# A change to a kernel

A Trainium2 kernel in raw Bass for eight cores. Each change is traced through the code before it is run; then its result is given, and at the end why.

## The inputs

From the reference program:

~~~python
kernel_name = 'mk_adaln_d1_jaxref_1024_45a2c3'
~~~

The reference program's inputs, by name, type and shape, before any split over the cores:

~~~text
L0_attn_X: float32 [8, 2048, 1024]
L0_attn_Wq: float32 [1024, 1024]
L0_attn_Wk: float32 [1024, 1024]
L0_attn_Wv: float32 [1024, 1024]
L0_attn_W_G: float32 [1024, 1024]
L0_attn_W_O: float32 [1024, 1024]
L0_ffn_W1: float32 [1024, 4096]
L0_ffn_b1: float32 [4096]
L0_ffn_quantum_phases: float32 [4096]
L0_ffn_quantum_weights_real: float32 [4096]
L0_ffn_quantum_weights_imag: float32 [4096]
L0_ffn_W2: float32 [4096, 1024]
L0_ffn_b2: float32 [1024]
L0_c: float32 [8, 1024]
L0_wmod: float32 [1024, 6144]
~~~

## The kernel

This version passes the check below. Parts that the changes do not touch are left out, as marked.

~~~python
import numpy as np
import ml_dtypes
from contextlib import ExitStack
import concourse.bass as bass
import concourse.mybir as mybir
from concourse.bass_utils import run_bass_kernel_spmd
F32 = mybir.dt.float32
BF16 = mybir.dt.bfloat16
AF = mybir.ActivationFunctionType
ALU = mybir.AluOpType
AX = mybir.AxisListType
S, D, H, DH = 2048, 1024, 8, 128
# ... lines 13 to 38 left out
MODSEG = {"sa": 0, "ca": 1, "ga": 2, "sb": 3, "cb": 4, "gb": 5}
COLUMN = {key: i for i, key in enumerate([(nm, k) for nm in ("ga", "sb", "cb", "gb") for k in range(8)])}
def stream_table():
    slot, nth, behind = [], [], {}
    count, last = [0] * 8, [None] * 8
    for i in range(len(STREAM)):
# ... lines 45 to 47 left out
        if last[s] is not None:
            behind[i] = last[s]
        count[s] += 1
        last[s] = i
    return slot, nth, behind
def row_slot_table():
    place = {}
    for k in range(8):
        place[("ga", k)] = k
        place[("wo", k)] = k if k < 4 else k + 4
    for nm in ("sb", "cb"):
        for k in range(8):
            place[(nm, k)] = (0, 1, 8, 9)[k % 4]
    for k in range(8):
        place[("gb", k)] = (2, 3, 0, 1)[k % 4]
    table, count = {}, [0] * 12
    for key, slot in place.items():
        table[key] = (slot, count[slot])
        count[slot] += 1
    return table
def xres_table():
# ... lines 69 to 80 stand in the diff
    first = len(order)
    for t in range(NT):
        for j in range(16 if t > 0 else 0):
            order.append(("vg", t, j))
        for s in range(8):
            n = 8 * t + s
            order.append(("q", n))
            order.append(("k", n))
            if t > 0:
                order.append(("wo", t - 1, s))
            if t == 0:
                order += [("hT", 1, dk) for dk in HT_STEP[s]]
    for fk in range(32):
        order.append(("w1", 0, fk))
        if 10 <= fk < 18:
            order.append(("wo", 3, fk - 10))
    wide = order.index(("wo", 3, 7)) + 1
    for t in range(NT):
        if t > 0:
            order += [("w1", t, fk) for fk in range(32)]
        if t == 0:
            order += [("w2", 0, m) for m in range(8)]
        else:
            for m in range(8):
                order.append(("w2", t, m))
    table, count = {}, [0] * 8
    for i, key in enumerate(order):
        b = i % 8 if i < first else (i - first) % 3 if i < wide else (i - wide + 3) % 8
# ... lines 109 to 111 left out
def build_program():
    nc = bass.Bass("TRN2", target_bir_lowering=False)
    X_h = nc.dram_tensor("L0_attn_X", [S, D], F32, kind="ExternalInput").ap()
# ... lines 115 to 118 left out
    Wo_h = nc.dram_tensor("L0_attn_W_O", [D, D], F32, kind="ExternalInput").ap()
# ... lines 120 to 124 left out
    wmT_h = nc.dram_tensor("wmod_T", [6 * D, D], F32, kind="ExternalInput").ap()
# ... lines 126 to 129 left out
    x2_h = nc.dram_tensor("x2_scratch", [S, D], F32).ap()
    out_h = nc.dram_tensor("OUT", [S, D], F32, kind="ExternalOutput").ap()
# ... lines 132 to 145 left out
    w2 = [at("w2q0", 81920, [128, 8, 1024], BF16), at("w2q1", 114688, [128, 8, 1024], BF16),
# ... lines 147 to 176 left out
    xres = [at(f"xres{i}", 188416 + 2048 * i if i < 3 else 192512 + 2048 * i, [128, 512]) for i in range(5)]
    quant = at("quant", 188416, [128, 6, 96])
    gb = at("gb", 194560, [128, 1024])
# ... lines 180 to 218 left out
    xr_of, xr_nth = xres_table()
    banks, order = bank_table()
    with ExitStack() as ctx:
        def sem(name):
            return ctx.enter_context(nc.semaphore(name))
        psum = [ctx.enter_context(nc.psum_tensor(f"pb{i}", [128, 512], F32)) for i in range(8)]
# ... lines 225 to 255 left out
        s_v = sem("s_dve_chain")
# ... lines 257 to 266 left out
        s_wqk = [sem(f"s_wqk_head{h}_loaded") for h in range(8)]
        s_w1 = [sem(f"s_w1q{q}_loaded") for q in range(4)]
        s_w2 = [sem(f"s_w2q{q}_loaded") for q in range(4)]
        s_sc = sem("s_scores_mm")
        s_ktp = sem("s_kT_mm")
        s_mask = sem("s_scores_masked")
        s_ktm = sem("s_kT_copied")
        s_kv = sem("s_kv_mm")
        s_m3 = sem("s_m123_ready")
        s_m4 = sem("s_m4_ready")
        s_mb = sem("s_mb_cast")
        s_mp = sem("s_mp_cast")
        s_av = sem("s_av_mm")
        s_gsq = sem("s_gn_squares")
        s_gstd = sem("s_gn_std")
        s_gated = sem("s_gated_ready")
        s_xl = [sem(f"s_xres{i}_loaded") for i in range(5)]
        s_st = [sem(f"s_xres{i}_stored") for i in range(5)]
        s_nmr = sem("s_ln_offset_ready")
        s_l2v = sem("s_ln2_var_ready")
        s_l2s = sem("s_ln2_std_ready")
# ... lines 288 to 293 stand in the diff
        s_gtr = [sem(f"s_gated{i}_transposed") for i in range(3)]
        s_h2 = sem("s_h_modulated_in_place")
        def wait_full(eng, key):
            b, u = banks[key]
            eng.wait_ge(s_full[b], u + 1)
        def wait_copied(eng, key):
            b, u = banks[key]
            eng.wait_ge(s_free[b], u + 1)
        def bank(key):
            return psum[banks[key][0]]
        def sem_full(key):
            return s_full[banks[key][0]]
        def sem_copied(key):
            return s_free[banks[key][0]]
        with nc.Block("blk") as blk:
            @blk.sync
            def _(sync):
                def stored(n):
                    sync.wait_ge(s_st[xr_of[n]], 16 * (xr_nth[n] + 1))
                def issue(key):
                    kind, k = key
                    i = ITEM[key]
                    dst = slots[slot_of[i]]
                    if kind in MODSEG:
                        src = wmT_h[MODSEG[kind] * 1024 + k * 128:MODSEG[kind] * 1024 + (k + 1) * 128, :]
                    elif kind == "x":
                        src = X_h[k * 128:(k + 1) * 128, :]
                    else:
                        for e in (2 * k, 2 * k + 1):
                            stored(e)
                        src = x2_h[k * 128:(k + 1) * 128, :]
                    if i in behind:
                        sync.wait_ge(s_cons, behind[i] + 1)
                    sync.dma_start(dst[:, :], src).then_inc(s_ld[slot_of[i]], 16)
                def res_load(n):
                    e = n % 32
                    rows, cs = slice((e // 2) * 128, (e // 2 + 1) * 128), slice((e % 2) * 512, (e % 2 + 1) * 512)
                    if n >= 32:
                        stored(e)
                        src = x2_h[rows, cs]
                    else:
                        src = X_h[rows, cs]
                    sync.dma_start(xres[xr_of[n]][:, :], src).then_inc(s_xl[xr_of[n]], 16)
                def res_store(n):
                    e = n % 32
                    rows, cs = slice((e // 2) * 128, (e // 2 + 1) * 128), slice((e % 2) * 512, (e % 2 + 1) * 512)
# ... lines 340 to 342 left out
                    else:
                        sync.wait_ge(s_outr, e + 1)
                        dst = out_h[rows, cs]
                    sync.dma_start(dst, xres[xr_of[n]][:, :]).then_inc(s_st[xr_of[n]], 16)
# ... lines 347 to 358 left out
                def transposed(tt):
                    for c in range(4):
                        last = ("x", 4 * tt + c) if tt < 4 else ("x2", 4 * (tt - 4) + c)
                        sync.wait_ge(s_cons, ITEM[last] + 1)
# ... lines 363 to 414 left out
                for g in range(8):
                    if g >= 2:
                        gated_transposed(14 + g)
                    res_store(8 + g)
                    if g % 2 == 0:
                        issue(("x2", g // 2))
                for n in (22, 23):
                    gated_transposed(n)
                wait_full(sync, ("k", 23))
                transposed(4)
                for g in range(8):
                    if g >= 2:
                        gated_transposed(22 + g)
                    res_store(16 + g)
                    if g % 2 == 0:
                        issue(("x2", 4 + g // 2))
                for n in (30, 31):
                    gated_transposed(n)
                for g in range(8):
                    res_store(24 + g)
                for t in range(NT):
# ... lines 436 to 448 stand in the diff
                    for dst, src in ((wq, Wq_h), (wk, Wk_h)):
                        gpsimd.dma_start(dst[:, h, :, :], src[h * 128:(h + 1) * 128, :]
                                         ).then_inc(s_wqk[h], 16)
                def centre_right(k):
                    gpsimd.wait_ge(s_vm, k + 1)
                    gpsimd.tensor_tensor(wv[:, k, 512:1024].rearrange("p (h d) -> p h d", h=4),
                                         wvf[k][:, 512:1024].rearrange("p (h d) -> p h d", h=4),
                                         vmean[:, k, 4:8].unsqueeze(2).to_broadcast([128, 4, 128]),
                                         ALU.add).then_inc(s_wvp, 1)
                def row_load(nm, k):
                    slot, _ = row_of[(nm, k)]
                    if nm in MODSEG:
                        src = wmT_h[MODSEG[nm] * 1024 + k * 128:MODSEG[nm] * 1024 + (k + 1) * 128, :]
                    else:
                        src = Wo_h[k * 128:(k + 1) * 128, :]
                    gpsimd.dma_start(rows[slot][:, :], src).then_inc(s_lr[slot], 16)
                def summed(nm, k):
                    gpsimd.wait_ge(s_col, COLUMN[(nm, k)] + 1)
                def w1_block(q, dk):
                    gpsimd.dma_start(w1[q][:, dk, :],
                                     W1_h[dk * 128:(dk + 1) * 128, q * 1024:(q + 1) * 1024]
                                     ).then_inc(s_w1[q], 16)
                def w2_block(q, f):
                    fk = 8 * q + f
                    gpsimd.dma_start(w2[q][:, f, :], W2_h[fk * 128:(fk + 1) * 128, :]).then_inc(s_w2[q], 16)
# ... lines 474 to 506 left out
                for k in range(2):
                    gpsimd.wait_ge(s_wod, WO_ORDER.index(k) + 1)
# ... lines 509 to 513 left out
                for k in range(2, 4):
                    row_load("sb", k)
                for k in range(4, 8):
                    summed("sb", k - 4)
                    row_load("sb", k)
                for k in range(8):
                    if k == 2:
                        hpre_free(3)
                    summed("sb" if k < 4 else "cb", k + 4 if k < 4 else k - 4)
                    row_load("cb", k)
                wait_full(gpsimd, ("wo", 1, 7))
                for k in range(2):
                    row_load("gb", k)
                for k in range(2, 4):
                    summed("cb", k + 2)
                    row_load("gb", k)
                for k in range(4, 8):
                    summed("gb", k - 4)
                    row_load("gb", k)
                for dk in range(8):
                    wait_full(gpsimd, ("vg", 3, 7 + dk))
# ... lines 535 to 542 stand in the diff
                gpsimd.wait_ge(s_gated, 32)
                for f in range(8):
                    wait_full(gpsimd, ("w1", 0, f + 8))
                    w2_block(0, f)
                for n in (28, 29):
                    gpsimd.wait_ge(s_st[xr_of[n]], 16 * (xr_nth[n] + 1))
                wait_copied(gpsimd, ("wo", 3, 6))
                gpsimd.dma_start(gbb2[:, :], b2_h.to_broadcast([128, D])).then_inc(s_b2, 16)
                gpsimd.wait_ge(s_cons, ITEM[("x2", 7)] + 1)
                for f in range(8):
                    wait_full(gpsimd, ("w1", 0, f + 16))
                    w2_block(1, f)
                wait_full(gpsimd, ("wo", 3, 7))
                for f in range(8):
                    wait_full(gpsimd, ("w1", 0, f + 24))
                    w2_block(2, f)
                for f in range(8):
                    w2_block(3, f)
            @blk.tensor
            def _(tensor):
                pos = [0]
# ... lines 564 to 570 left out
                def transposes_h(tt, dk):
# ... lines 572 to 574 left out
                    for c in range(4):
                        mm = tensor.matmul(p[:, c * 128:(c + 1) * 128], hpre[:, c, dk * 128:(dk + 1) * 128],
                                           id_bf[:, :], start=True, stop=True)
                    mm.then_inc(sem_full(("hT", tt, dk)), 1)
                def first_transposes():
                    p = [take(("hT", 0, dk)) for dk in range(8)]
                    for c in range(4):
                        tensor.wait_ge(s_x0n, c + 1)
                        for dk in range(8):
                            mm = tensor.matmul(p[dk][:, c * 128:(c + 1) * 128],
                                               hpre[:, c, dk * 128:(dk + 1) * 128],
                                               id_bf[:, :], start=True, stop=True)
                            if c == 3:
                                mm.then_inc(sem_full(("hT", 0, dk)), 1)
                def first_g():
                    p = [take(("vg", 0, j)) for j in range(8)]
                    for dk in range(8):
                        tensor.wait_ge(s_hc, dk + 1)
                        tensor.wait_ge(s_wg[dk], 16)
                        for j in range(8):
                            _, half, c = vg_kind(0, j)
                            tensor.matmul(p[j][:, :], hT1[:, dk, c * 128:(c + 1) * 128],
                                          wg[:, dk, half * 512:(half + 1) * 512], start=(dk == 0), stop=False)
                    for dk in range(6):
                        tensor.wait_ge(s_sab, dk + 1)
                        for j in range(8):
                            half = vg_kind(0, j)[1]
                            tensor.matmul(p[j][:, :], sa_b[:, dk, :], wg[:, dk, half * 512:(half + 1) * 512],
                                          start=False, stop=False)
                    tensor.wait_ge(s_sab, 8)
                    for j in range(8):
                        half = vg_kind(0, j)[1]
                        for dk in (6, 7):
                            mm = tensor.matmul(p[j][:, :], sa_b[:, dk, :], wg[:, dk, half * 512:(half + 1) * 512],
                                               start=False, stop=(dk == 7))
                        mm.then_inc(sem_full(("vg", 0, j)), 1)
                def first_v():
                    p = {}
                    for dk in range(8):
# ... lines 614 to 619 left out
                        for j in range(8, 16):
                            _, half, c = vg_kind(0, j)
                            if dk == 0:
                                p[j] = take(("vg", 0, j))
                            mm = tensor.matmul(p[j][:, :], hT0[:, dk, c * 128:(c + 1) * 128],
                                               wv[:, dk, half * 512:(half + 1) * 512],
                                               start=(dk == 0), stop=(dk == 7))
                            if dk == 7:
                                mm.then_inc(sem_full(("vg", 0, j)), 1)
                def gate_rows(i):
# ... lines 630 to 633 left out
                    for half in range(2):
                        tensor.matmul(psum[3 + half][:, :], ones[:, :], diag[i][:, 4 * half:4 * half + 4, :],
                                      start=True, stop=True).then_inc(s_rowf, 1)
                def vg(t, j):
                    w, half, c = vg_kind(t, j)
                    p = take(("vg", t, j))
                    wt = wv if w == "v" else wg
                    for dk in range(8):
# ... lines 642 to 646 left out
                        mm = tensor.matmul(p[:, :], hT_of(t)[:, dk, c * 128:(c + 1) * 128],
                                           wt[:, dk, half * 512:(half + 1) * 512],
                                           start=(dk == 0), stop=(dk == 7))
                    mm.then_inc(sem_full(("vg", t, j)), 1)
                def proj(name, wt, n):
# ... lines 652 to 655 left out
                    for dk in range(8):
                        mm = tensor.matmul(p[:, :], wt[:, h, dk, :], hT_of(t)[:, dk, :],
                                           start=(dk == 0), stop=(dk == 7))
                    mm.then_inc(sem_full((name, n)), 1)
                def skt(n):
# ... lines 661 to 670 left out
                    for c in range(4):
                        mm = tensor.matmul(psum[3][:, c * 128:(c + 1) * 128], k[:, c, :], q[:, c, :],
                                           start=True, stop=True)
                    mm.then_inc(s_sc, 1)
                    if n > 0:
                        tensor.wait_ge(s_ktm, n)
                    for c in range(4):
                        mm = tensor.matmul(psum[4][:, c * 128:(c + 1) * 128], k[:, c, :], id_bf[:, :],
                                           start=True, stop=True)
                    mm.then_inc(s_ktp, 1)
                moved = [0]
                def gt(n):
                    tensor.wait_ge(s_gated, n + 1)
                    if moved[0] > 0:
                        tensor.wait_ge(s_gtc, moved[0])
                    moved[0] += 1
                    last = min(n + 2, 8 * (n // 8) + (6 if n % 8 == 4 else 7))
                    if n < 24:
                        tensor.wait_ge(s_m4, last + 1)
                    else:
                        tensor.wait_ge(s_m3, last + 1)
                    for c in range(4):
                        mm = tensor.matmul(psum[5][:, c * 128:(c + 1) * 128], gated[n % 3][:, c, :], id_bf[:, :],
                                           start=True, stop=True)
                    mm.then_inc(s_gtp, 1)
                def kv(n):
# ... lines 697 to 708 left out
                    for c in range(4 if n < 24 else 3):
                        mm = tensor.matmul(psum[5][:, c * 128:(c + 1) * 128], ktm[n % 2][:, c, :],
                                           v_sb[:, c, h * 128:(h + 1) * 128], start=True, stop=True)
                    mm.then_inc(s_kv, 1)
                def av(n):
# ... lines 714 to 721 left out
                    for c in range(4):
                        out = p[:, c * 128:(c + 1) * 128]
                        cross = t > 0 or c > 0
                        mm = tensor.matmul(out, abuf[n % 2][:, c, :], v_sb[:, c, h * 128:(h + 1) * 128],
                                           start=True, stop=not cross)
                        if cross:
                            st = mp[:, h, :] if c == 0 else mb[:, c - 1, :]
                            mm = tensor.matmul(out, qring[n % 3][:, c, :], st, start=False, stop=True)
                    mm.then_inc(s_av, 1)
                def out_proj(t, g):
                    c, half = g // 2, g % 2
                    p = take(("wo", t, g))
                    if g == 0:
                        if 8 * t in GT_BY_PE:
                            tensor.wait_ge(s_gtc, GT_BY_PE.index(8 * t + 7) + 1)
                        else:
                            for i in range(3):
                                tensor.wait_ge(s_gtr[i], 16 * len([n for n in GT_BY_DMA
                                                                   if n % 3 == i and n < 8 * t + 8]))
                        if t == 0:
                            tensor.wait_ge(s_wod, 8)
                    for h in range(8):
                        mm = tensor.matmul(p[:, :], gT[t % 2][:, h, c * 128:(c + 1) * 128],
                                           wo[:, h, half * 512:(half + 1) * 512],
                                           start=(h == 0), stop=(h == 7))
                    mm.then_inc(sem_full(("wo", t, g)), 1)
                def tail(t, j):
                    n0 = 8 * t
                    if j == 0:
                        skt(n0 + 7)
                        if t == 3:
                            av(n0 + 6)
                        if n0 in GT_BY_PE:
                            gt(n0 + 4)
                    elif j == 1:
                        if t < 3:
                            av(n0 + 6)
# ... lines 759 to 771 stand in the diff
                tensor.wait_ge(s_ones, 1)
                for half in range(2):
                    tensor.matmul(psum[6 + half][:, :], ones[0:1, :], c_row[:, half * 512:(half + 1) * 512],
                                  start=True, stop=True).then_inc(s_crm, 1)
                tensor.wait_ge(s_id, 16)
                tensor.wait_ge(s_silu, 2)
                first_transposes()
                first_g()
                first_v()
                for t in range(NT):
                    for j in range(16 if t > 0 else 0):
                        tail(t - 1, j)
                        if t == 1 and j == 11:
                            gate_rows(0)
                        vg(t, j)
                    for s in range(8):
                        n = 8 * t + s
                        proj("q", wq, n)
                        if s >= 2 and t > 0:
                            av(n - 2)
                        if s >= 1:
                            skt(n - 1)
                        if s >= 4 and n in GT_BY_PE:
                            gt(n - 4)
# ... lines 796 to 802 left out
                        for dk in HT_STEP[s] if t == 0 else []:
                            transposes_h(1, dk)
                for t in range(NT):
                    for fk in range(32):
# ... lines 807 to 814 left out
                        for dk in range(8):
                            if fk == 0:
                                tensor.wait_ge(s_h2, 8 * (t + 2) + dk + 1)
                            mm = tensor.matmul(p[:, :], w1[q][:, dk, f * 128:(f + 1) * 128], hT0[:, dk, :],
                                               start=(dk == 0), stop=(dk == 7))
                        mm.then_inc(sem_full(("w1", t, fk)), 1)
                        if t == 0 and 10 <= fk < 18:
                            out_proj(3, fk - 10)
                            if fk == 17:
                                tensor.wait_ge(s_mask, 32)
                                tensor.wait_ge(s_ktm, 32)
                                tensor.wait_ge(s_m3, 32)
                                tensor.wait_ge(s_gtc, len(GT_BY_PE))
                                tensor.wait_ge(s_gated, 32)
                                tensor.wait_ge(s_rowc, 4)
                    if t == 0:
                        down = []
                        for q in (0, 1):
                            tensor.wait_ge(s_w2[q], 128)
                            tensor.wait_ge(s_act, 8 * q + 8)
                            for m in range(8):
                                if q == 0:
                                    down.append(take(("w2", 0, m)))
                                w2_part(down[m], m, range(8 * q, 8 * q + 8), q == 0, False)
                        for m in range(8):
                            for q in (2, 3):
                                if m == 0:
                                    tensor.wait_ge(s_w2[q], 128)
                                    tensor.wait_ge(s_act, 8 * q + 8)
                                mm = w2_part(down[m], m, range(8 * q, 8 * q + 8), False, q == 3)
                            mm.then_inc(sem_full(("w2", 0, m)), 1)
# ... lines 846 to 851 stand in the diff
                                mm = w2_part(p, m, range(8 * q, 8 * q + 8), q == 0, q == 3)
                            mm.then_inc(sem_full(("w2", t, m)), 1)
                assert pos[0] == len(order) and moved[0] == len(GT_BY_PE)
            @blk.scalar
            def _(scalar):
                def hT_copy(tt, dk):
                    key = ("hT", tt, dk)
                    wait_full(scalar, key)
                    scalar.activation(hT_of(tt)[:, dk, :], bank(key)[:, :], AF.Identity,
                                      bias=sa_c[:, dk:dk + 1], scale=ca_c[:, dk:dk + 1]
                                      ).then_inc(sem_copied(key), 1)
                def modulate(tt, dk):
                    sc, bi = (ca_c, sa_c) if tt < 4 else (cb_c, sb_c)
                    if dk == 0:
                        for c in range(4):
                            scalar.wait_ge(s_tr[c], 16 * (tt - 1))
                        if tt == 4:
                            scalar.wait_ge(s_bcol, 1)
                    scalar.activation(hT_of(tt)[:, dk, :], hT_of(tt)[:, dk, :], AF.Identity,
                                      bias=bi[:, dk:dk + 1], scale=sc[:, dk:dk + 1]).then_inc(s_h2, 1)
                def first_scale(dk):
# ... lines 873 to 887 left out
                def gate_copy(i, dst):
                    for half in range(2):
                        scalar.wait_ge(s_rowf, 2 * i + half + 1)
                        scalar.activation(dst[:, half * 512:(half + 1) * 512], psum[3 + half][:, :], AF.Copy
                                          ).then_inc(s_rowc, 1)
                def vg_copy(t, j):
                    w, half, c = vg_kind(t, j)
# ... lines 895 to 899 left out
                    scalar.activation(dst[:, c, half * 512:(half + 1) * 512], bank(key)[:, :],
                                      AF.Copy if w == "v" else AF.Silu).then_inc(sem_copied(key), 1)
                def k_copy(n):
                    key = ("k", n)
                    wait_full(scalar, key)
                    scalar.activation(kring[n % 2][:, :, :], bank(key)[:, :], AF.Copy
                                      ).then_inc(sem_copied(key), 1)
                def gt_copy(n):
                    scalar.wait_ge(s_gtp, GT_BY_PE.index(n) + 1)
                    scalar.activation(gT[(n // 8) % 2][:, n % 8, :], psum[5][:, :], AF.Copy).then_inc(s_gtc, 1)
# ... lines 910 to 933 left out
                def ln_std(b):
                    scalar.wait_ge(s_lnv, b)
                    scalar.activation(stdA[:, :], mvA[:, :, 1], AF.Sqrt, bias=cols[:, 8:9]
                                      ).then_inc(s_lns, 1)
# ... lines 938 to 940 left out
                                      bias=cols[:, 8:9]).then_inc(s_l2s, 1)
                def tail_before(t, j):
                    n0 = 8 * t
                    if j == 0:
                        ktm_copy(n0 + 7)
                        if t == 3:
                            squares(n0 + 6)
                        if n0 in GT_BY_PE:
                            gt_copy(n0 + 4)
                        if t >= 1:
                            ln2_std(t - 1)
                    elif j == 1:
                        if t < 3:
                            squares(n0 + 6)
                            m4_cast(n0 + 6)
                        else:
                            m_cast(n0 + 7)
                    elif j == 3:
                        squares(n0 + 7)
                        if t < 3:
                            m4_cast(n0 + 7)
# ... lines 962 to 969 stand in the diff
                scalar.dma_start(vecs[:, :], vec_h).then_inc(s_vecs, 16)
                scalar.dma_start(keep[:, :], cst_h["keep"]).then_inc(s_keep, 16)
                for half in range(2):
                    scalar.wait_ge(s_crm, half + 1)
                    scalar.activation(silu_r[:, half * 512:(half + 1) * 512], psum[6 + half][:, :], AF.Silu
                                      ).then_inc(s_silu, 1)
                scalar.wait_ge(s_cols, 16)
                for c in range(4):
                    scalar.wait_ge(s_x0v, c + 1)
                    scalar.activation(stdA[:, c:c + 1], mvA[:, c, 1:2], AF.Sqrt, bias=cols[:, 8:9]
                                      ).then_inc(s_x0s, 1)
                for dk in range(8):
                    wait_full(scalar, ("hT", 0, dk))
                    scalar.activation(hT0[:, dk, :], bank(("hT", 0, dk))[:, :], AF.Copy
                                      ).then_inc(sem_copied(("hT", 0, dk)), 1)
                for dk in range(8):
                    first_scale(dk)
                    if dk == 2:
                        scalar.wait_ge(s_qarg, 1)
                        scalar.activation(quant[:, 4, 0:64], quant[:, 2, 0:64], AF.Sin).then_inc(s_qsin, 1)
                        scalar.activation(dummy[:, 0:1], cols[:, 0:1], AF.Silu)
                for dk in range(8):
                    first_modulate(dk)
                for j in range(8):
                    vg_copy(0, j)
                for k in range(1, 8):
                    centre_left(k)
                for t in range(NT):
                    for j in range(16) if t > 0 else range(12, 16):
                        if t > 0:
                            tail_before(t - 1, j)
                        if t == 1 and j == 11:
                            gate_copy(0, ga)
                        vg_copy(t, j)
                        if t > 0:
                            tail_behind(t - 1, j)
                        if t == 1 and j == 14:
                            ln_std(2)
                        if t == 2 and j == 9:
                            ln_std(3)
                    for s in range(8):
                        n = 8 * t + s
                        if s >= 1:
                            ktm_copy(n - 1)
                        if s >= 4 and n in GT_BY_PE:
                            gt_copy(n - 4)
                        if t == 0:
                            k_copy(n)
                        if s >= 2:
                            squares(n - 2)
                            if t < 3:
                                m4_cast(n - 2)
                        if t > 0:
                            k_copy(n)
                        if s >= 1:
# ... lines 1025 to 1031 stand in the diff
                                scalar.activation(hpre[:, c, :], slots[slot_of[ITEM[("x", 4 + c)]]][:, :],
                                                  AF.Identity, bias=nmrA[:, c:c + 1], scale=rstdA[:, c:c + 1]
                                                  ).then_inc(s_cons, 1)
                        if t == 0:
                            for dk in HT_STEP[s]:
                                hT_copy(1, dk)
                        else:
                            for dk in MOD_STEP[s]:
                                modulate(t + 1, dk)
                for t in range(NT):
                    for fk in range(32):
                        key, n = ("w1", t, fk), 32 * t + fk
                        if t == 0:
                            tail_before(3, fk)
                        if t == 0 and fk == 9:
                            gate_copy(1, gb)
                        wait_full(scalar, key)
                        if n >= 2:
                            wait_copied(scalar, ("w1", (n - 2) // 32, (n - 2) % 32))
                        scalar.activation(u_b[n % 2][:, :], bank(key)[:, :], AF.Sin,
                                          bias=be_c[:, fk:fk + 1], scale=0.1).then_inc(s_sin, 1)
# ... lines 1053 to 1060 left out
            def _(vector):
                chained = [0]
                def after(inst):
                    chained[0] += 1
                    inst.then_inc(s_v, 1)
                    vector.wait_ge(s_v, chained[0])
# ... lines 1067 to 1070 left out
                def quantum_args():
# ... lines 1072 to 1075 left out
                    after(vector.scalar_tensor_tensor(x[:, 64:96], b1, 0.1, th, ALU.mult, ALU.add))
                    after(vector.tensor_scalar(k, x, float(1.0 / np.pi), MAGIC, ALU.mult, ALU.add))
                    after(vector.tensor_scalar(k, k, MAGIC, None, ALU.subtract))
                    after(vector.scalar_tensor_tensor(r, k, -PI_HI, x, ALU.mult, ALU.add))
                    after(vector.scalar_tensor_tensor(r, k, -PI_LO, r, ALU.mult, ALU.add))
                    vector.sem_inc(s_qarg, 1)
                def quantum_signs():
                    k, r, p, sg = [quant[:, i, :] for i in (1, 2, 3, 5)]
                    after(vector.tensor_scalar(p, k, 0.5, MAGIC, ALU.mult, ALU.add))
                    after(vector.tensor_scalar(p, p, MAGIC, None, ALU.subtract))
                    after(vector.scalar_tensor_tensor(p, p, -2.0, k, ALU.mult, ALU.add))
                    after(vector.scalar_tensor_tensor(p, p, -2.0, p, ALU.mult, ALU.mult))
                    after(vector.tensor_scalar(sg, p, 1.0, None, ALU.add))
                    vector.tensor_copy(be_c[:, :], r[:, 64:96])
                def quantum_amplitude():
# ... lines 1091 to 1093 left out
                    after(vector.tensor_mul(sc[:, 0:64], sc[:, 0:64], sg[:, 0:64]))
                    vector.tensor_mul(sc[:, 0:32], sc[:, 0:32], wi)
                    after(vector.tensor_mul(sc[:, 32:64], sc[:, 32:64], wr))
                    after(vector.tensor_add(sc[:, 0:32], sc[:, 0:32], sc[:, 32:64]))
                    after(vector.scalar_tensor_tensor(sc[:, 0:32], sc[:, 0:32], 0.1, wi, ALU.mult, ALU.mult))
                    after(vector.tensor_mul(ap_c[:, :], sc[:, 0:32], sg[:, 64:96]))
                    vector.sem_inc(s_qdone, 1)
                def ln_stats(srcs, part=range(4)):
# ... lines 1102 to 1107 left out
                    after(op)
# ... lines 1109 to 1111 left out
                def ln_normalise(b, srcs, used, part=range(4)):
                    if 0 in part:
                        vector.wait_ge(s_lns, b)
                        after(vector.reciprocal(rstdA[:, :], stdA[:, :]))
# ... lines 1116 to 1122 left out
                def ln2_reciprocal(t):
                    vector.wait_ge(s_l2s, t + 1)
                    after(vector.reciprocal(rstd2[:, 4 * t:4 * t + 4], std2[:, 4 * t:4 * t + 4]))
# ... lines 1126 to 1131 left out
                def first_stats(c):
                    vector.wait_ge(s_x0[c], 16)
                    vector.bn_stats(st6[:, c, 0, :], x0[c][:, 0:512])
                    after(vector.bn_stats(st6[:, c, 1, :], x0[c][:, 512:1024]))
                    after(vector.bn_aggr(mvA[:, c, :], st6[:, c, :, :]))
                    vector.sem_inc(s_x0v, 1)
                def first_normalise(c):
                    vector.wait_ge(s_x0s, c + 1)
                    after(vector.reciprocal(rstdA[:, c:c + 1], stdA[:, c:c + 1]))
# ... lines 1141 to 1163 left out
                def clamp_column(nm, col, dg):
                    vector.wait_ge(s_col, COLUMN[(nm, 7)] + 1)
                    after(vector.tensor_scalar(sgn_c[:, :], col[:, :], 0.0, 0.5, ALU.is_ge, ALU.subtract))
                    after(vector.scalar_tensor_tensor(col[:, :], col[:, :], 2.0, sgn_c[:, :], ALU.mult, ALU.mult))
                    after(vector.tensor_scalar(col[:, :], col[:, :], 0.25, 2.0, ALU.max, ALU.mult))
                    after(vector.tensor_mul(col[:, :], sgn_c[:, :], col[:, :]))
# ... lines 1170 to 1174 left out
                def wv_means(k):
                    mean = vmean[:, k, :]
                    vector.wait_ge(s_wvf[k], 16)
                    after(vector.tensor_reduce(mean, wvf[k][:, :].rearrange("p (h d) -> p h d", h=8),
# ... lines 1179 to 1186 left out
                def first_v_copy(j):
                    key = ("vg", 0, j)
                    _, half, c = vg_kind(0, j)
                    wait_full(vector, key)
                    vector.tensor_copy(v_sb[:, c, half * 512:(half + 1) * 512], bank(key)[:, :]
                                       ).then_inc(sem_copied(key), 1)
                def q_copy(n):
                    key = ("q", n)
                    wait_full(vector, key)
                    vector.tensor_copy(qring[n % 3][:, :, :],
                                       bank(key)[:, :].rearrange("p (c d) -> p c d", c=4)
# ... lines 1198 to 1205 left out
                def states(n):
# ... lines 1207 to 1213 left out
                    for c in range(4 if t < 3 else 3):
# ... lines 1215 to 1218 left out
                        else:
                            src = mst[:, h, :] if c == 0 else ch[:, c - 1, :]
                            op = vector.scalar_tensor_tensor(dst, src, GAMMA_C[h], kv, ALU.mult, ALU.add)
                        if c < 2:
                            after(op)
# ... lines 1224 to 1229 left out
                def gate(n):
                    h = n % 8
                    vector.wait_ge(s_gstd, n + 1)
                    after(vector.reciprocal(grs[:, n % 2, :], gstd[:, n % 2, :]))
                    if n >= 3 and n - 3 in GT_BY_PE:
                        vector.wait_ge(s_gtp, GT_BY_PE.index(n - 3) + 1)
# ... lines 1236 to 1245 left out
                def residual(t, g):
                    key, n = ("wo", t, g), 8 * t + g
                    xr = xres[xr_of[n]]
                    wait_full(vector, key)
                    vector.wait_ge(s_xl[xr_of[n]], 16 * (xr_nth[n] + 1))
                    vector.tensor_add(xr[:, :], bank(key)[:, :], xr[:, :]).then_inc(sem_copied(key), 1)
                    wait_copied(vector, key)
                    op = vector.bn_stats(st6w[:, g % 2, :], xr[:, :])
                    if g % 2 == 1:
                        after(op)
                        vector.bn_aggr(mv2[:, 4 * t + g // 2, :], st6w[:, :, :]).then_inc(s_l2v, 1)
                def tail(t, j):
                    n0 = 8 * t
                    if j == 0:
                        mask(n0 + 7)
                        if t >= 1:
                            ln2_reciprocal(t - 1)
                    elif j == 1:
                        states(n0 + 7)
                        gate(n0 + 6)
                    elif j == 3:
                        gate(n0 + 7)
# ... lines 1268 to 1295 left out
                for t in range(NT):
                    for j in range(16 if t > 0 else 0):
# ... lines 1298 to 1320 left out
                        if t == 3 and j == 6:
# ... lines 1322 to 1328 left out
                            for k in range(4):
                                mod_column("gb", k, gb_c)
                    for s in range(8):
# ... lines 1332 to 1354 left out
                        if t == 3 and s in (0, 1, 3, 5):
                            mod_column("gb", 4 + (s + 1) // 2, gb_c)
                for t in range(NT):
                    if t == 2:
                        ln2_reciprocal(3)
                    for fk in range(32):
# ... lines 1361 to 1363 left out
                        tb = t_b[n % 2]
# ... lines 1365 to 1367 left out
                        vector.scalar_tensor_tensor(tb[:, :], u_b[n % 2][:, :], ap_c[:, fk:fk + 1],
                                                    bank(key)[:, :], ALU.mult, ALU.add
                                                    ).then_inc(sem_copied(key), 1)
                        wait_copied(vector, key)
                        vector.tensor_scalar(act[:, fk, :], tb[:, :], b1_c[:, fk:fk + 1], 0.0,
                                             ALU.add, ALU.max).then_inc(s_act, 1)
                        if t == 0 and 10 <= fk < 18:
                            residual(3, fk - 10)
                        if t == 0 and fk == 4:
                            clamp_column("gb", gb_c, diag[1])
                        if t == 0 and 5 <= fk < 9:
                            ln2_normalise(1, fk - 5)
                        if t == 0 and fk == 27:
                            vector.wait_ge(s_b2, 16)
                            vector.wait_ge(s_rowc, 4)
                            vector.tensor_mul(gbb2[:, :], gbb2[:, :], gb[:, :]).then_inc(s_gbb2, 1)
                        if 1 <= t < 3 and fk in (20, 22, 24, 26):
                            ln2_normalise(t + 1, (fk - 20) // 2)
                    for m in range(8):
                        key, e = ("w2", t, m), 8 * t + m
                        n, cs = 32 + e, slice((m % 2) * 512, (m % 2 + 1) * 512)
                        tb, xr = t_b[m % 2], xres[xr_of[n]]
                        if e == 0:
# ... lines 1391 to 1396 stand in the diff
                        vector.tensor_add(xr[:, :], xr[:, :], tb[:, :]).then_inc(s_outr, 1)
    return nc
_CACHED = {}
def kernel(**inputs):
    nc = _CACHED.get("nc")
    if nc is None:
        nc = build_program()
        _CACHED["nc"] = nc
    cst = host_constants()
    def f32(k):
        return np.ascontiguousarray(np.asarray(inputs[k]))
    def columns(a, n):
        return np.asarray(a).reshape(n, 128).T
    X, Cc = f32("L0_attn_X"), f32("L0_c")
    base = {}
    for k in ["L0_attn_Wv", "L0_attn_W_G", "L0_attn_W_O", "L0_ffn_W1", "L0_ffn_W2"]:
        base[k] = f32(k)
    for k in ["Wq", "Wk"]:
        w = f32("L0_attn_" + k).reshape(8, 128, 8, 128).transpose(2, 1, 0, 3)
        base[k + "_by_head"] = np.ascontiguousarray(w).reshape(D, D)
    wm = f32("L0_wmod").reshape(D, 6, D)
# ... lines 1418 to 1432 left out
~~~

## The check

Each version is built for the chip and then run in the instruction-level simulator with its race detector on. The run must end, and the outputs must be finite and agree with the reference within bounds. A version can fail by a data race, a semaphore race, a deadlock, NaN or inf, wrong values, a read of memory that it has not written, or a refusal by the build. The simulator fills memory that was never written with NaN and refuses most reads of bytes that still belong to an earlier tile.

## Change 1, to the kernel above

~~~diff
--- before.py
+++ after.py
@@ -69,12 +69,13 @@
     place = [n % 5 if n < 32 else (n - 32) % 3 for n in range(64)]
     return place, [place[:n].count(place[n]) for n in range(64)]
 GT_BY_PE = [n for n in range(32) if n // 8 in (0, 3)]
+GT_TAIL = [(3, 5, 7), (), (), (4, 6, 8)]
 GT_BY_DMA = [n for n in range(32) if n not in GT_BY_PE]
 WO_ORDER = (4, 5, 0, 1, 2, 3, 6, 7)
 def vg_kind(t, j):
     first, second = ("g", "v") if t == 0 else ("v", "g")
     return (first if j < 8 else second), (j % 8) // 4, j % 4
-HT_STEP = [[], [], [], [], [0], [1, 2], [3, 4], [5, 6, 7]]
+HT_STEP = [[], [], [], [], [], [0, 1], [2, 3, 4], [5, 6, 7]]
 MOD_STEP = [[], [], [0], [1], [2, 3], [4], [5, 6], [7]]
 def bank_table():
     order = [("hT", 0, dk) for dk in range(8)] + [("vg", 0, j) for j in range(16)]
@@ -288,6 +289,7 @@
         s_sin = sem("s_sin_ready")
         s_act = sem("s_act_ready")
         s_outr = sem("s_out_ready")
+        s_half = sem("s_last_tile_left_half_mm")
         s_tr = [sem(f"s_hpre{c}_transposed") for c in range(4)]
         s_gtp = sem("s_gated_transposed_mm")
         s_gtc = sem("s_gated_transposed_copied")
@@ -436,13 +438,18 @@
                     if 1 <= t < 3:
                         for c in range(4):
                             issue(("x2", 4 * t + 4 + c))
-                    for m in range(8):
+                    for m in range(8 if t < 3 else 7):
                         if t < 3 and m == 0:
                             wait_full(sync, ("w1", t, 31))
                             transposed(5 + t)
                         res_store(32 + 8 * t + m)
-                for n in range(61, 64):
+                for i in range(2):
+                    sync.wait_ge(s_outr, 32 + i)
+                    sync.dma_start(out_h[1920:2048, 512 + 256 * i:768 + 256 * i],
+                                   xres[xr_of[63]][:, 256 * i:256 * i + 256]).then_inc(s_st[xr_of[63]], 16)
+                for n in (61, 62):
                     stored(n)
+                sync.wait_ge(s_st[xr_of[63]], 16 * (xr_nth[63] + 2))
             @blk.gpsimd
             def _(gpsimd):
                 def head_weights(h):
@@ -535,8 +542,8 @@
                     w1_block(0, dk)
                 for h in range(8):
                     wait_full(gpsimd, ("q", 24 + h))
-                    w1_block(1, h)
-                    w1_block(2, h)
+                    for b in (2 * h, 2 * h + 1):
+                        w1_block(1 + b // 8, b % 8)
                 for h in range(8):
                     wait_full(gpsimd, ("w1", 0, h) if h > 0 else ("k", 31))
                     w1_block(3, h)
@@ -759,13 +766,13 @@
                         kv(n0 + 7)
                     elif j == 3:
                         av(n0 + 7)
-                    if j in (3, 5, 7) and n0 in GT_BY_PE:
-                        gt(n0 + 4 + j // 2)
-                def w2_part(p, m, fks, first, last):
+                    if j in GT_TAIL[t]:
+                        gt(n0 + 5 + GT_TAIL[t].index(j))
+                def w2_part(p, m, fks, first, last, lo=0, hi=512):
                     c, half = m // 2, m % 2
                     for fk in fks:
-                        mm = tensor.matmul(p[:, :], act[:, fk, c * 128:(c + 1) * 128],
-                                           w2[fk // 8][:, fk % 8, half * 512:(half + 1) * 512],
+                        mm = tensor.matmul(p[:, lo:hi], act[:, fk, c * 128:(c + 1) * 128],
+                                           w2[fk // 8][:, fk % 8, half * 512 + lo:half * 512 + hi],
                                            start=(first and fk == fks[0]), stop=(last and fk == fks[-1]))
                     return mm
                 tensor.wait_ge(s_crow, 16)
@@ -846,6 +853,10 @@
                     else:
                         for m in range(8):
                             p = take(("w2", t, m))
+                            if t == 3 and m == 7:
+                                w2_part(p, m, range(32), True, True, 0, 256).then_inc(s_half, 1)
+                                w2_part(p, m, range(32), True, True, 256, 512).then_inc(sem_full(("w2", t, m)), 1)
+                                continue
                             for q in range(4):
                                 if m == 0:
                                     tensor.wait_ge(s_act, 32 * t + 8 * q + 8)
@@ -962,8 +973,8 @@
                 def tail_behind(t, j):
                     if j == 1 and t < 3:
                         m_cast(8 * t + 7)
-                    if j in (3, 5, 7) and 8 * t in GT_BY_PE:
-                        gt_copy(8 * t + 4 + j // 2)
+                    if j in GT_TAIL[t]:
+                        gt_copy(8 * t + 5 + GT_TAIL[t].index(j))
                 scalar.dma_start(c_row[:, :], c_h).then_inc(s_crow, 16)
                 scalar.dma_start(cols[:, :], cst_h["cols"]).then_inc(s_cols, 16)
                 scalar.dma_start(id_bf[:, :], cst_h["id_bf"]).then_inc(s_id, 16)
@@ -1025,7 +1036,7 @@
                             m_cast(n - 1)
                         if t == 0 and s == 2:
                             ln_std(1)
-                        if t == 0 and s == 3:
+                        if t == 0 and s == 4:
                             scalar.wait_ge(s_nmr, 1)
                             scalar.wait_ge(s_cons, ITEM[("x", 5)] + 1)
                             for c in (2, 3):
@@ -1391,6 +1402,17 @@
                             vector.wait_ge(s_gbb2, 1)
                         vector.wait_ge(s_xl[xr_of[n]], 16 * (xr_nth[n] + 1))
                         after(vector.tensor_add(xr[:, :], xr[:, :], gbb2[:, cs]))
+                        if e == 31:
+                            for i in range(2):
+                                ps = slice(256 * i, 256 * i + 256)
+                                if i == 0:
+                                    vector.wait_ge(s_half, 1)
+                                else:
+                                    wait_full(vector, key)
+                                after(vector.tensor_mul(tb[:, ps], bank(key)[:, ps],
+                                                        gb[:, 512 + 256 * i:768 + 256 * i]))
+                                vector.tensor_add(xr[:, ps], xr[:, ps], tb[:, ps]).then_inc(s_outr, 1)
+                            continue
                         wait_full(vector, key)
                         vector.tensor_mul(tb[:, :], bank(key)[:, :], gb[:, cs]).then_inc(sem_copied(key), 1)
                         wait_copied(vector, key)
~~~

### Trace

1. Hunks in order.
 - Tables: `GT_TAIL` is new, and `HT_STEP` moves hT(1) to steps 5 to 7.
 - Semaphore `s_half` is new.
 - Sync tail: seven stores for t=3, then two half stores of n=63 and a wait of `xr_nth[63] + 2`.
 - gpsimd: the order of `w1_block` for q=1 and q=2.
 - Tensor: `gt` trips through `GT_TAIL`, and `w2_part` gains `lo`, `hi`.
 - Tensor: `("w2", 3, 7)` becomes two half-width groups in one bank.
 - Scalar: `gt_copy` follows `GT_TAIL`, and normalising x chunks 2 and 3 moves from s=3 to s=4.
 - Vector: e=31 is handled in two halves of 256 columns.

2. `HT_STEP`. `bank_table`, the tensor loop and the scalar loop all read this one list, so bank assignments stay in step. Counts: 2+3+3 = 8. At s=6 the order is q6, k6, hT2, hT3, hT4 over three banks. Does a take block for ever? Scalar runs `k_copy(6)` and then the hT copies in the same order, and vector copies q. A later take waits only on an earlier copy that needs nothing later from tensor in the printed lines. At s=7 the count is three, as before.

3. The normalising of chunks 2 and 3 runs at s=4, and the first `transposes_h(1, 0)` is now at s=5. Scalar still waits `s_cons` for x5 first, so the increment order 5, 6, 7 holds. Could `nmrA` or `rstdA` be rewritten before scalar reads them at s=4? `ln_normalise(2)` waits `s_lns` at 2, which comes from `ln_std(2)` at t=1, j=14, later on scalar's own queue. The `rstdA` rewrite is therefore ordered; the lines that write `nmrA` are not printed.

4. `GT_TAIL`. For t=0, j=3,5,7 gives n=5,6,7, equal to the old 4+j//2. For t=3, j=4,6,8 gives 29, 30, 31. `gt(29)` needs `s_gated` 30 and `s_m3` 32 (last = min(31, 31)). `gt(30)` needs the copy of 29, which scalar issues at fk=4. `out_proj(3, 0)` at fk=10 waits `s_gtc` at 16, and fk=8 precedes it on tensor. `gate(31)` waits on `gt(28)`, still at j=0. No cycle appears.

5. Does the later `gt(31)` expose `gated` to a DMA? `w2_block(0, 0)` waits `("w1", 0, 8)`. The call of `tail(3, fk)` is in unprinted lines, but after the fk matmuls the printed code holds only `out_proj` and waits, so the call stands before them. Matmuls complete in program order, so that wait covers `gt(31)` at fk=8. `w1_block(3, 7)` waits only on `w1(0, 7)`; whether `w1[3]` shares bytes with `gated` is not printed.

6. `w1_block` order. h=0..3 now writes q=1, dk=0..7, and h=4..7 writes q=2, dk=0..7. Each block occurs once, so each `s_w1[q]` still reaches 128. Is any overwritten weight still needed? For q=2, blocks 2h-8 and 2h-7 follow q(24+h), and these indices never exceed h, so an overlay on `wq` by head would stay safe. For q=1 the block index runs ahead (dk=1 after q(24)), which is safe unless `w1[1]` lies on `wq`. The addresses are left out, so nothing is charged here.

7. Sync tail. The loop stores n=56..62. For n=63, e=31: rows 1920:2048 and columns 512:1024, matching 512:768 and 768:1024. `s_outr` is 31 after e=30, then 32 and 33; sync waits 32 and 33. Slot of 63 is 31 % 3 = 1. Earlier uses are 7 (1, 6, ..., 31) and 10 (33, ..., 60), so nth = 17. The final wait is 16*19 = 304, exactly 17 plus 2 transfers. Two DMAs share a semaphore, but only the full sum is awaited, so an early fill cannot satisfy it.

8. Vector e=31 in SBUF. `tb[:, ps]` and `xr[:, ps]` halves are disjoint, each `tensor_mul` passes `after`, and the `gbb2` add is chained first. The store of half 0 reads columns 0:256 while vector writes 256:512, so no bytes overlap. `gb` is 1024 wide and the slice ends at 1024. The omitted `sem_copied` belongs to the last user of its bank, so no later take needs it.

9. Tensor m=7. `w2[fk // 8][:, fk % 8, 512:768]` and then `768:1024` are in range. All activations and w2 were awaited at m=0. The second group has start=True, which clears bits over the whole bank but not data; the first group has ended, so its sums stay right.

10. Who reads while the second half runs? `w2_part(..., 0, 256).then_inc(s_half, 1)` fires on completion of the first group. Tensor goes straight on to 32 matmuls writing `p[:, 256:512]`, with no wait. Vector passes `vector.wait_ge(s_half, 1)` and runs `tensor_mul(tb[:, ps], bank(key)[:, ps], ...)` on columns 0:256 of that same `[128, 512]` fp32 tile, which is one 2 KiB bank. Are the two separated by bank or quadrant? No: both span all 128 partitions of one bank. The Trainium skill's PSUM page says a TensorE write and a VectorE read of the same bank and quadrant collide even at disjoint columns, that the hardware does not arbitrate, and that guarding must be by bank.

11. Is the overlap real in time? Thirty-two matmuls of 256 columns take over 3 µs at 2.4 GHz. Vector needs well under 1 µs for 256 columns and is otherwise only waiting, unless it lags by a whole tile. For i=1 it waits `wait_full`, so only i=0 is exposed. Other printed places signal a bank only after its last matmul (`if c == 3`, `if dk == 7`), so this is the first split bank.

12. Weighing: control flow, counts, shapes and arithmetic close. The w1 reorder rests on unprinted addresses. The certain fault is the unordered VectorE read beside TensorE writes in one PSUM bank at e=31. The forecast is a reported bank conflict, a data race. A pass remains possible if the detector compares bytes only, since the columns are disjoint.

Verdict before the run: it fails with a data race (chance of passing: 31 in 100).

### Result

The version failed with a data race.

~~~text
PsumBankConflict: PSUM bank conflict (core 0): DVE READ(pb0) and the earlier PE WRITE(pb0) both use PSUM bank 0, partitions 0-31, and nothing orders them: the earlier instruction is PE instruction #4171 and engine DVE is only synchronized with PE instructions through #4150.
Prior Instruction I-6007 :  PE Matmult out=[dt.float32@pb0_set+256:[[512, 128], [1, 256]]] in=[dt.bfloat16@w2q2_63_set+4864:[[8192, 128], [1, 256]], dt.bfloat16@act_65_set+10624:[[16384, 128], [1, 128]]] start_tensor_calc=False stop_tensor_calc=False tile_size=(128, 128) tile_position=(0, 0) 
Current Instruction I-9403 : DVE TensorTensor out=[dt.float32@t1_132_set:[[512, 128], [1, 256]]] in=[dt.float32@pb0_set:[[512, 128], [1, 256]], dt.float32@gb_126_set+512:[[1024, 128], [1, 256]]] op=AluOpType.mult  update:S[s_dve_chain]++1
~~~

## Trying a fix

Step 10 found this: DVE's `pb0` read in I-9403 is ordered through PE #4150, while I-6007, PE #4171, writes `pb0_set+256`. The halves need separate banks. A ninth t=3 entry in `bank_table` gives the right half bank 1, whose previous user `("w2", 3, 0)` signals its copy.

~~~diff
--- before.py
+++ after.py
@@ -103,5 +103,5 @@
             order += [("w2", 0, m) for m in range(8)]
         else:
-            for m in range(8):
+            for m in range(8 if t < 3 else 9):
                 order.append(("w2", t, m))
     table, count = {}, [0] * 8
@@ -856,5 +856,6 @@
                             if t == 3 and m == 7:
                                 w2_part(p, m, range(32), True, True, 0, 256).then_inc(s_half, 1)
-                                w2_part(p, m, range(32), True, True, 256, 512).then_inc(sem_full(("w2", t, m)), 1)
+                                p = take(("w2", t, 8))
+                                w2_part(p, m, range(32), True, True, 256, 512).then_inc(sem_full(("w2", t, 8)), 1)
                                 continue
                             for q in range(4):
@@ -1409,4 +1410,5 @@
                                     vector.wait_ge(s_half, 1)
                                 else:
+                                    key = ("w2", t, 8)
                                     wait_full(vector, key)
                                 after(vector.tensor_mul(tb[:, ps], bank(key)[:, ps],
~~~

Vector reads the left half from bank 0 while tensor writes the right half into bank 1. The extra `take` keeps `pos[0] == len(order)` and likely waits for the copy of `("w2", 3, 0)`, which needs nothing later from tensor. Appending at the end moves no earlier bank. Left-out lines of `take` and the two stores on one semaphore remain small risks; the reported fault came near the end, so an earlier hidden race is unlikely. Chance of passing: 90 in 100.

The patched version passed the check.

The run confirms that the halves in banks 0 and 1 satisfy the detector, though the patched version was not run on a chip. The patch cures the fault and keeps the early left half, the half stores and the overlap of vector's read with tensor's second group. It costs one more bank use. What `take` waits for was a guess at left-out lines, marked likely. No other printed place has the slip.

## Why change 1 failed

The rule comes from the Trainium skill's PSUM page: two engines' accesses must be ordered per bank and quadrant, even at disjoint columns. Before the change, `("w2", 3, 7)` was one group of full width. Its semaphore rose with its last matmul and vector read only after `wait_full`, so no tensor write to that bank could run beside the read.

On a chip the page gives PSUM_COLLISION, status 1004 and mostly wrong read data when the accesses coincide; not run.

The trace in hindsight. Step 10 decided it, with the true cause; step 11 sized the overlap soundly: 32·(256/2.4 + 2.5) ≈ 3.5 µs for the second group, against roughly 0.4 µs for vector's read.

Step 9 is false in "All activations and w2 were awaited at m=0": for t=3 only `s_act` is awaited there; the `s_w2` waits are in the t=0 block, q 0 and 1 before the `m` loop.

The first result settles step 12's doubt: for two engines' unordered accesses in PSUM the detector goes by bank and quadrant, not bytes. The patched version keeps the `w1_block` order and `GT_TAIL` and passes, so steps 5 and 6 hold in the simulator; their addresses, and the `nmrA` writer in step 3, were left out.

To carry over. When a matmul output is split so that another engine can start on one half early, check that the halves lie in different PSUM banks (or quadrants), or that a wait keeps the other half's matmuls apart from the read, since unordered accesses to disjoint columns of one bank and quadrant still conflict.
